# A change to a kernel

A Trainium2 kernel in raw Bass. Each change is traced through the code before it is run; then its result is given, and at the end why.

## The inputs

From the reference program:

~~~python
kernel_name = 'mk_prb_d1_jaxref_r4_63addc'
_drawn_inputs = setup_inputs
def setup_inputs(seed: int=0):
    np.random.seed(seed)
    _w = jnp.asarray
    def _L0_attn_setup():
        import jax, jax.numpy as jnp
        import numpy as np
        N_HEADS = 16
        ROPE_BASE = 10000.0
        def _rope(x):
            B, L, H, Dh = x.shape
            half = Dh // 2
            inv_freq = 1.0 / ROPE_BASE ** (jnp.arange(0, half, dtype=jnp.float32) / half)
            ang = jnp.arange(L, dtype=jnp.float32)[:, None] * inv_freq[None, :]
            cos = jnp.concatenate([jnp.cos(ang), jnp.cos(ang)], axis=-1).astype(x.dtype)
            sin = jnp.concatenate([jnp.sin(ang), jnp.sin(ang)], axis=-1).astype(x.dtype)
            cos = cos[None, :, None, :]
            sin = sin[None, :, None, :]
            x1, x2 = (x[..., :half], x[..., half:])
            rot = jnp.concatenate([-x2, x1], axis=-1)
            return x * cos + rot * sin
        key = jax.random.key(seed)
        k1, k2, k3 = jax.random.split(key, 3)
        B, L, D = (2, 512, 256)
        x = jax.random.normal(k1, (B, L, D), dtype=jnp.float32)
        w_qkv = jax.random.normal(k2, (3 * D, D), dtype=jnp.float32) * D ** (-0.5)
        w_out = jax.random.normal(k3, (D, D), dtype=jnp.float32) * D ** (-0.5)
        return {'x': x, 'w_qkv': w_qkv, 'w_out': w_out}
    _L0_attn_in = _L0_attn_setup()
    def _L0_ffn_setup():
        import jax, jax.numpy as jnp
        import numpy as np
        DIM = 256
        HIDDEN = 768
        SCALE = 1.0 / 127.0
        def _dequant(w_int, dtype):
            return w_int.astype(dtype) * jnp.asarray(SCALE, dtype)
        key = jax.random.key(seed)
        k_x, k_g, k_u, k_d = jax.random.split(key, 4)
        x = jax.random.normal(k_x, (4, 512, DIM), dtype=jnp.float32)
        w_gate = jax.random.randint(k_g, (HIDDEN, DIM), -127, 128, dtype=jnp.int32)
        w_up = jax.random.randint(k_u, (HIDDEN, DIM), -127, 128, dtype=jnp.int32)
        w_down = jax.random.randint(k_d, (DIM, HIDDEN), -127, 128, dtype=jnp.int32)
        return {'x': x, 'w_gate': w_gate, 'w_up': w_up, 'w_down': w_down}
    _L0_ffn_in = _L0_ffn_setup()
    _d = {'L0_attn_x': _L0_attn_in['x'], 'L0_attn_w_qkv': _L0_attn_in['w_qkv'], 'L0_attn_w_out': _L0_attn_in['w_out'], 'L0_ffn_w_gate': _L0_ffn_in['w_gate'], 'L0_ffn_w_up': _L0_ffn_in['w_up'], 'L0_ffn_w_down': _L0_ffn_in['w_down']}
    _x0 = _d['L0_attn_x']
    _d['L0_attn_x'] = jax.random.normal(jax.random.fold_in(jax.random.key(seed), 1), (4, 2048, 256), dtype=_x0.dtype)
    del _x0
    return _d
def setup_inputs(seed=0):
    import zlib
    import numpy as np
    out = dict(_drawn_inputs(seed))
    spreads = {}
    factors = {'L0_attn_w_qkv': 8.0, 'L0_attn_w_out': 8.0}
    for name, (base, spread) in spreads.items():
        noise = np.random.default_rng([zlib.crc32(name.encode()), seed]).standard_normal(out[name].shape)
        drawn = base * np.exp(spread * noise) if base else spread * noise
        out[name] = jnp.asarray(drawn.astype(out[name].dtype))
    for name, factor in factors.items():
        out[name] = (out[name] * factor).astype(out[name].dtype)
    return out
~~~

## The kernel

This version passes the check below. Parts that the changes do not touch are left out, as marked.

~~~python
from contextlib import ExitStack
import concourse.bass as bass
from concourse import mybir
F32 = mybir.dt.float32
BF16 = mybir.dt.bfloat16
F16 = mybir.dt.float16
I32 = mybir.dt.int32
ALU = mybir.AluOpType
ACT = mybir.ActivationFunctionType
AX = mybir.AxisListType
RMAX = bass.bass_isa.ReduceOp.max
P = 128
DH = 16
BANK = 512
TILES = 16
BLK = 4
PARTS = 2
Q_PART = [0, 1, 0]
K_PART = [0, 0, 1]
ROWS = len(Q_PART) * DH
HALF = 64
STAB_PARTS = 3
STAB_STEPS = 5
QK_LOADS = 2 * (2 + 2)
SLOTS = 4
LAG = 3
RING = 3
Y_BUFS = 8
UNROLL = SLOTS * TILES
PRODUCTS = [(0, 0), (0, 1), (1, 0)]
EXACT_PRODUCTS = [(0, 0), (1, 0)]
EPS = 1e-5
QUANT_SCALE = 1.0 / 127.0
X_SCALE = 2.0 ** 11
QK_SCALE = 2.0 ** 3
STAB_ONE = 2.0 ** 15
W_SCALE = 2.0 ** 13
H_SCALE = 2.0 ** 10
EXACT_INT = 2.0 ** 11
EXPONENT = 0x7F800000
TWO_EXPONENTS = float(254 << 23)
def layer_program(nc, x, w_qkv, w_out, w_gate, w_up, w_down, cos_tab, sin_tab, ident_in, out, y_dram, qk_dram, inv_dram):
    TOKENS, D = x.shape
    HID = w_gate.shape[0]
    H = D // DH
    KT = D // P
    HT = HID // P
    NT = TOKENS // P
    NBLK = NT // BLK
    HEADS = (TOKENS // (TILES * P)) * H
    SCALE = float(DH) ** -0.5
    assert D == 256 and KT == 2 and HEADS % SLOTS == 0 and HEADS > H
    x_blocks = x.rearrange("(k t p) d -> k p t d", p=P, t=BLK)
    y_blocks = y_dram.rearrange("(k t p) d -> k p t d", p=P, t=BLK)
    out_blocks = out.rearrange("(k t p) d -> k p t d", p=P, t=BLK)
    keep = ExitStack()
    def sb(stack, name, shape, dt=F32):
        return stack.enter_context(nc.sbuf_tensor(name, shape, dt))
    def sem(name):
        return keep.enter_context(nc.semaphore(name))
    PAIRS = BLK + HT
    PAIR_BANK = [6, 4, 2, 6, 4, 2, 6, 4, 2, 4]
    DOWN_BANK = [6, 7, 2, 3]
    H_BUFS = 4
    PREFIX = 3
    LN_STEPS = 5 + 3 * 4
    N_STAGED = 2 * KT
    ident = sb(keep, "ident", [P, P])
    identh = sb(keep, "identh", [P, P], F16)
    v_space = sb(keep, "v_space", [P, max(NT * D, (3 * D * D + D * D + 5 * HID * D + (3 * D + 2 * HID) * D) // P)])
    v_all = v_space[:, 0:NT * D].rearrange("p (t h d) -> p t h d", h=H, d=DH)
    woT = sb(keep, "woT", [P, KT, D])
    exp_scale = sb(keep, "exp_scale", [P, 2])
    sa = ExitStack()
    WCOLS = 3 * KT * D + 2 * KT * HID
    w16 = sb(sa, "w16", [P, 2, WCOLS], F16)
    o0 = 0
    wqkvT = w16[:, :, o0:o0 + KT * 3 * D].rearrange("p a (k e) -> p a k e", k=KT)
# ... lines 79 to 81 left out
    wuT = w16[:, :, o0:o0 + KT * HID].rearrange("p a (k e) -> p a k e", k=KT)
    wdT = sb(sa, "wdT", [P, 2, HT, D], F16)
    NROW = 3 * D // P + 2 * HT
    largest = sb(sa, "largest", [P, NROW])
# ... lines 86 to 112 left out
    xn = sb(sa, "xn", [P, BLK, D])
    xnT = sb(sa, "xnT", [P, 2, KT, BLK * P], F16)
    rot_c = sb(sa, "rot_c", [P, 2, 2 * D])
    rot_s = sb(sa, "rot_s", [P, 2, 2 * D])
    qk_rot = sb(sa, "qk_rot", [P, BLK, 2 * D])
    parts = sb(sa, "parts", [P, BLK, PARTS, 2 * D], F16)
    staged = sb(sa, "staged", [P, PARTS, 2 * KT, BLK * P], F16)
    silu = sb(sa, "silu", [P, 2, BANK])
    h32 = sb(sa, "h32", [P, H_BUFS, BANK])
    hT = sb(sa, "hT", [P, 2, HT, BLK * P], F16)
    y_blk = sb(sa, "y_blk", [P, BLK, D])
    n0 = 0
    nat = {}
    for nm, rows, cols in (("qkv", 3 * D, D), ("o", D, D), ("d", D, HID), ("gi", HID, D), ("ui", HID, D), ("di", D, HID),
                           ("dT", HID, D)):
        n = rows // P * cols
        nat[nm] = v_space[:, n0:n0 + n]
        if nm.endswith("i"):
            nat[nm] = nat[nm].bitcast(I32)
        nat[nm] = nat[nm].rearrange("p (t c) -> p t c", c=cols)
        n0 += n
    n16 = NROW * D // 2
    nat16 = v_space[:, n0:n0 + 2 * n16].bitcast(F16).rearrange("p (a t c) -> p a t c", a=2, c=D)
    n0 += 2 * n16
    wdT32 = nat["dT"]
    sa.close()
    sB = ExitStack()
    q_op = sb(sB, "q_op", [P, SLOTS, TILES * P], F16)
    k_op = sb(sB, "k_op", [P, SLOTS, TILES * P], F16)
    probs = sb(sB, "probs", [P, 2, TILES * P])
    v_op = sb(sB, "v_op", [P, 2, TILES, 32])
    row_max = sb(sB, "row_max", [P, 2, TILES, 2])
    neg_max = sb(sB, "neg_max", [P, TILES])
    neg_rem = sb(sB, "neg_rem", [P, TILES])
    neg_unit = sb(sB, "neg_unit", [P, TILES])
    zero = sb(sB, "zero", [P, TILES])
    unit = sb(sB, "unit", [P, TILES])
    stab = sb(sB, "stab", [P, P // TILES, TILES], F16)
    stabT = sb(sB, "stabT", [STAB_PARTS * TILES, P], F16)
    acc_sb = sb(sB, "acc_sb", [P, 2, BANK])
    sums = sb(sB, "sums", [P, TILES])
    inv_sum = sb(sB, "inv_sum", [P, TILES])
    inv_rows = sb(sB, "inv_rows", [P, BANK])
    oT_first = sb(sB, "oT_first", [P, KT, TILES * P])
    y_in = sb(sB, "y_in", [P, Y_BUFS, BLK, D])
    sB.close()
    def oT_of(n):
        if n == 0:
            return oT_first[:, :, :]
        return v_space[:, (n - 1) * TILES * D:n * TILES * D].rearrange("p (k n) -> p k n", k=KT)
    psum = keep.enter_context(nc.psum_tensor("psum", [P, 8 * BANK], F32))
    def bank(n, cols=BANK):
        return psum[:, n * BANK:n * BANK + cols]
    wqkv_loaded = sem("wqkv_loaded")
    wgate_loaded = sem("wgate_loaded")
    wup_loaded = sem("wup_loaded")
    wdown_loaded = sem("wdown_loaded")
# ... lines 170 to 194 left out
    hhi_ready = sem("hhi_ready")
    hlo_ready = sem("hlo_ready")
    rope_ready = sem("rope_ready")
    qk_ready = sem("qk_ready")
    part_hi = sem("part_hi")
    parts_ready = sem("parts_ready")
    partsT_full = sem("partsT_full")
    partsT_saved = sem("partsT_saved")
    staged_out = sem("staged_out")
    down_full = sem("down_full")
    y_ready = sem("y_ready")
    y_out = sem("y_out")
    b_const = sem("b_const")
    qk_loaded = [sem(f"qk_loaded{s}") for s in range(SLOTS)]
    stab_loaded = sem("stab_loaded")
    s1_full = sem("s1_full")
    s1_used = sem("s1_used")
    s2_full = sem("s2_full")
    s2_used = sem("s2_used")
    pv_done = sem("pv_done")
    acc_saved = sem("acc_saved")
    v_ready = sem("v_ready")
    max_ready = sem("max_ready")
    stab_step = sem("stab_step")
    sums_moved = sem("sums_moved")
    sum_inv = sem("sum_inv")
    inv_stored = sem("inv_stored")
    inv_spread = sem("inv_spread")
    o_ready = sem("o_ready")
    o_placed = sem("o_placed")
    proj_full = sem("proj_full")
    yin_loaded = [sem(f"yin_loaded{b}") for b in range(Y_BUFS)]
    res_ready = sem("res_ready")
    res_out = [sem(f"res_out{b}") for b in range(Y_BUFS)]
    wt_blocks = [(a, r0 + j, k) for a in range(2) for r0, n in ((0, 3 * D // P), (3 * D // P, HT), (3 * D // P + HT, HT))
                 for k in range(KT) for j in range(n)]
    WG = len(wt_blocks) // 8
    N1 = HEADS * TILES
    FIRST2 = TILES + LAG
    STAB_AT = TILES + 1
    SAVE_AT = FIRST2 + TILES + 1
    INV_AT = SAVE_AT + 6
    STEPS_B = N1 + (INV_AT - TILES) + 1
    STAB_ITEMS = 2
    HEAD_ITEMS = 4 * TILES + STAB_ITEMS
    assert HEAD_ITEMS % RING == 0
    PRO = INV_AT
    BODIES = (N1 - PRO) // UNROLL
    def head_of(g, at):
        h, r = divmod(g - at, TILES)
        return h if r == 0 and 0 <= h < HEADS else None
    def sequence_of(h):
        n = h >> (H.bit_length() - 1)
        if not isinstance(h, int):
            n.max_val = HEADS // H - 1
        return n
    def before(g, at):
        return min(max((g - at + TILES - 1) // TILES, 0), HEADS)
    def items_before(g):
        return 4 * min(max(g - FIRST2, 0), N1) + STAB_ITEMS * before(g, STAB_AT)
    def extra_items(g):
        return STAB_ITEMS * (head_of(g, STAB_AT) is not None)
    def run_steps(eng, step):
        for c in range(PRO):
            step(c, 0)
        if BODIES:
            with eng.Fori(0, BODIES) as i:
                for c in range(PRO, PRO + UNROLL):
                    step(c, i)
        for c in range(PRO + UNROLL * BODIES, STEPS_B):
            step(c, 0)
    MAT_MAX_READY, SCALES_READY, DOWN_SPLIT, LO_MAX_READY = 5, 20, 29, 31
    NQ = 3 * D // P
    NSPLIT = 2 + 2 * HT
    def split_unit(n):
        if n < 2:
            r0, r1 = ((0, 2 * D // P), (2 * D // P, NQ))[n]
            return nat["qkv"][:, r0:r1, :], scale_m[:, n:n + 1], slice(r0, r1)
        n -= 2
        return (nat["gi" if n < HT else "ui"][:, n % HT:n % HT + 1, :], scale_gu[:, n:n + 1],
                slice(NQ + n, NQ + n + 1))
    block = keep.enter_context(nc.Block())
    @block.sync
    def _(sp):
# ... lines 279 to 287 left out
        def load_x(k):
            sp.wait_ge(xn_ready, k)
            sp.dma_start(x_ln[:, :, :], x_blocks[k]).then_inc(x_loaded, 16)
        def block_a(k, left):
            if left >= 2:
                load_x(k + 2)
            sp.wait_ge(partsT_saved, BLK * (k + 1))
            for qg in range(2 * KT):
                dst = qk_dram[qg // KT, :, (qg % KT) * P:(qg % KT + 1) * P, bass.ds(k * (BLK * P), BLK * P)]
                sp.dma_start(dst.rearrange("a r n -> r a n"), staged[:, :, qg, :]).then_inc(staged_out, 16)
            sp.wait_ge(y_ready, BLK * (k + 1))
            sp.dma_start(y_blocks[k], y_blk[:, :, :]).then_inc(y_out, 16)
            if left >= 1:
                sp.dma_start(x_res[:, :, :], x_blocks[k + 1]).then_inc(xres_loaded, 16)
# ... lines 302 to 310 left out
        sp.wait_ge(down_full, BLK * NBLK)
        def load_head(hl, i):
            h = hl + SLOTS * i
            s = hl % SLOTS
            head = (h & (H - 1)) * DH
            tok = sequence_of(h) * (TILES * P)
            src = qk_dram[:, :, bass.ds(head, DH), bass.ds(tok, TILES * P)]
            for r in (0, HALF):
                sp.dma_start(q_op[r:r + 2 * DH, s, :], src[0, 0:2]).then_inc(qk_loaded[s], 16)
                sp.dma_start(k_op[r:r + DH, s, :], src[1, 0]).then_inc(qk_loaded[s], 16)
                sp.dma_start(q_op[r + 2 * DH:r + 3 * DH, s, :], src[0, 0]).then_inc(qk_loaded[s], 16)
                sp.dma_start(k_op[r + DH:r + 3 * DH, s, :], src[1, 0:2]).then_inc(qk_loaded[s], 16)
        def load_stab(hl, i):
            h = hl + SLOTS * i
            g = TILES * hl + STAB_AT
            sp.wait_ge(s2_used, items_before(g) + STAB_ITEMS + HEAD_ITEMS * SLOTS * i)
            for r in (0, HALF):
                dst = q_op[r + ROWS:r + ROWS + STAB_PARTS, hl % SLOTS, :].rearrange("a (t n) -> a t n", t=TILES)
                sp.dma_start(dst, stabT[:, :]).then_inc(stab_loaded, 16)
        def place_output(h):
# ... lines 331 to 338 left out
            for j in range(4):
                sp.dma_start(inv_rows[32 * j:32 * j + DH, :],
                             inv_dram[:, j * BANK:(j + 1) * BANK].to_broadcast([DH, BANK])).then_inc(inv_spread, 16)
            sp.wait_ge(o_ready, h + 1)
            row = m * DH % P
# ... lines 344 to 346 left out
        def load_y(k):
            b, r = k % Y_BUFS, k // Y_BUFS
            if r >= 1:
                sp.wait_ge(res_out[b], 16 * r)
            sp.dma_start(y_in[:, b], y_blocks[k]).then_inc(yin_loaded[b], 16)
        def store_out(k):
            sp.wait_ge(res_ready, 2 * (k + 1))
            sp.dma_start(out_blocks[k], y_in[:, k % Y_BUFS]).then_inc(res_out[k % Y_BUFS], 16)
# ... lines 355 to 367 left out
        STORED_EARLY = 4
# ... lines 369 to 380 left out
    def _(pe):
        def turn_x(k, first):
            pe.wait_ge(xn_ready, k + 1)
            if not first:
                pe.wait_ge(partsT_saved, BLK * k)
            for c in range(KT):
                for t in range(BLK):
                    mm = pe.transpose(bank(c)[:, t * P:(t + 1) * P], xn[:, t, c * P:(c + 1) * P], ident[:, :])
                mm.then_inc(xT_full, 1)
# ... lines 390 to 418 left out
        def block_a(k, last, ffn_products):
# ... lines 420 to 444 left out
            for j in range(HT):
# ... lines 446 to 452 left out
                if 1 <= j <= BLK:
# ... lines 454 to 461 left out
                    for n in range(PARTS * 2 * KT):
                        a, qg = divmod(n, 2 * KT)
                        mm = pe.transpose(turned[:, n * P:(n + 1) * P], parts[:, t, a, qg * P:(qg + 1) * P], identh[:, :])
                    mm.then_inc(partsT_full, 1)
            if not last:
                turn_x(k + 1, False)
            def down(t, hidden):
                for j in hidden:
                    for n, (hp, wp) in enumerate(ffn_products):
                        mm = pe.matmul(bank(DOWN_BANK[t], D), hT[:, hp, j, t * P:(t + 1) * P], wdT[:, wp, j, :],
                                       start=(j == 0 and n == 0), stop=(j == HT - 1 and n == len(ffn_products) - 1))
                return mm
            for n in (HT - 2, HT - 1, HT):
                pe.wait_ge(hhi_ready, HT * k + n)
# ... lines 476 to 478 left out
                for t in range(PREFIX):
                    mm = down(t, range(HT - 2) if n == HT - 2 else [n - 1])
                    if n == HT:
                        mm.then_inc(down_full, 1)
            for t in range(PREFIX, BLK):
                down(t, range(HT)).then_inc(down_full, 1)
        def blocks_a(ffn_products):
            block_a(0, False, ffn_products)
            with pe.Fori(1, NBLK - 1) as k:
                block_a(k, False, ffn_products)
            block_a(NBLK - 1, True, ffn_products)
        pe.wait_ge(lo_bits_ready, 1)
        lo_bits = pe.value_load(lo_max[0:1, 2, 0:1].bitcast(I32))
# ... lines 492 to 496 left out
        pe.wait_ge(y_ready, BLK * NBLK)
        pe.wait_ge(partsT_saved, BLK * NBLK)
        def project(q):
            k, t = divmod(q, BLK)
            if q == 0:
                pe.wait_ge(s1_used, 2 * N1)
            if t == 0:
                pe.wait_ge(o_placed, 64 * H * (k // BLK + 1))
            if k >= 2 and t % 2 == 0:
                pe.wait_ge(res_ready, 2 * (k - 2) + t // 2 + 1)
            tok = k % BLK * BLK + t
            for c in range(KT):
                mm = pe.matmul(psum[:, 2 * (k % 2) * BANK + t * D:2 * (k % 2) * BANK + (t + 1) * D],
                               oT_of(k // BLK)[:, c, tok * P:(tok + 1) * P], woT[:, c, :], start=(c == 0), stop=(c == KT - 1))
            if t % 2 == 1:
                mm.then_inc(proj_full, 1)
        def max_half(c, i, half):
            hl, t = divmod(c, TILES)
            if t == 0 and half == 0:
                pe.wait_ge(qk_loaded[hl % SLOTS], 16 * QK_LOADS * (hl // SLOTS + 1 + i))
            n = 2 * c + half
            if n >= 2:
                pe.wait_ge(s1_used, n - 1 + 2 * UNROLL * i)
            s = hl % SLOTS
            for j in range(2):
                cols = (2 * half + j) * BANK
                r = HALF * j
                mm = pe.matmul(bank(2 * half + j), q_op[r:r + ROWS, s, t * P:(t + 1) * P], k_op[r:r + ROWS, s, cols:cols + BANK],
                               start=True, stop=True)
            mm.then_inc(s1_full, 1)
        def step(c, i):
            item = items_before(c)
            def take_bank(item):
                if item >= RING:
                    pe.wait_ge(s2_used, item - RING + 1 + HEAD_ITEMS * SLOTS * i)
                return 4 + item % RING
            if c < N1:
                max_half(c, i, 0)
            h = head_of(c, STAB_AT)
            if h is not None:
                pe.wait_ge(stab_step, STAB_STEPS * (h + 1 + SLOTS * i))
                b = take_bank(item)
                pe.transpose(bank(b).bitcast(F16)[:, 0:P], stab[:, :, :].rearrange("p a t -> p (a t)"),
                             identh[:, :]).then_inc(s2_full, STAB_ITEMS)
                item += STAB_ITEMS
            g2 = c - FIRST2
            def weigh_v(g3):
                if 0 <= g3 < N1:
                    h, t = divmod(g3, TILES)
                    if t == 0:
                        pe.wait_ge(v_ready, h + 1 + SLOTS * i)
                        if h >= 1:
                            pe.wait_ge(acc_saved, h + SLOTS * i)
                    pe.wait_ge(s2_used, items_before(c - 1) + extra_items(c - 1) + 4 + HEAD_ITEMS * SLOTS * i)
                    for j in range(4):
                        mm = pe.matmul(bank(7)[32 * j:32 * j + 32, :], v_op[:, h % 2, t, :], probs[:, g3 % 2, j * BANK:(j + 1) * BANK],
                                       start=(t == 0), stop=(t == TILES - 1), tile_position=(0, 32 * j))
                    mm.then_inc(pv_done, 1)
            for j in range(4):
                if j == 2 and c < N1:
                    max_half(c, i, 1)
                if j == 3:
                    weigh_v(g2 - 1)
                if 0 <= g2 < N1:
                    h, t = divmod(g2, TILES)
                    if t == 0 and j == 0:
                        pe.wait_ge(stab_loaded, 32 * (h + 1 + SLOTS * i))
                    b = take_bank(item)
                    r = HALF * (j % 2)
                    e = r + ROWS + STAB_PARTS
                    pe.matmul(bank(b), k_op[r:e, h % SLOTS, t * P:(t + 1) * P], q_op[r:e, h % SLOTS, j * BANK:(j + 1) * BANK],
                              start=True, stop=True).then_inc(s2_full, 1)
                    item += 1
            if c > N1:
                project(c - N1 - 1)
        run_steps(pe, step)
        for q in range(STEPS_B - N1 - 1, NBLK * BLK):
            project(q)
    @block.scalar
    def _(act):
        def x_hi(k):
            for c in range(KT):
                act.wait_ge(xT_full, KT * k + c + 1)
                nc.scalar.activation(xnT[:, 0, c, :], bank(c), ACT.Copy, scale=X_SCALE).then_inc(xT_saved, 1)
        x_hi(0)
        act.wait_ge(prep, SCALES_READY)
        for n in range(NSPLIT):
            src, sc, rows = split_unit(n)
            nc.scalar.activation(nat16[:, 0, rows, :], src, ACT.Copy, scale=sc).then_inc(hi_ready, 1)
        act.wait_ge(wd_full, 1)
        nc.scalar.activation(woT[:, :, :].rearrange("p k e -> p (k e)"), bank(0), ACT.Copy).then_inc(wd_saved, 1)
        act.wait_ge(wd_full, 2)
        for j in range(HT):
            nc.scalar.activation(wdT32[:, j, :], psum[:, BANK + j * D:BANK + (j + 1) * D], ACT.Copy,
                                 scale=h_inv[:, j:j + 1]).then_inc(wd_saved, 1)
        w_flat = w16[:, :, :].rearrange("p a n -> p (a n)")
        for grp in range(WG):
            act.wait_ge(wt_full, grp + 1)
            nc.scalar.activation(w_flat[:, grp * 8 * P:(grp + 1) * 8 * P], bank(4 + grp % 4).bitcast(F16),
                                 ACT.Copy).then_inc(wt_saved, 1)
        def h_hi(k, j):
            act.wait_ge(pair_used, PAIRS * k + BLK + j + 1)
            nc.scalar.activation(hT[:, 0, j, :], h32[:, j % H_BUFS, :], ACT.Copy).then_inc(hhi_ready, 1)
        def hi_part(k, t):
            act.wait_ge(qk_ready, BLK * k + t + 1)
            if not (isinstance(k, int) and k == 0):
                act.wait_ge(partsT_full, BLK * k)
            nc.scalar.activation(parts[:, t, 0, :], qk_rot[:, t, :], ACT.Copy).then_inc(part_hi, 1)
        def block_a(k, last):
            for t in range(BLK):
                hi_part(k, t)
            for j in range(HT):
                act.wait_ge(pair_full, PAIRS * k + BLK + j + 1)
                nc.scalar.activation(silu[:, j % 2, :], bank(PAIR_BANK[BLK + j]), ACT.Silu,
                                     scale=gate_fix[:, j:j + 1]).then_inc(silu_ready, 1)
                if 1 <= j <= BLK:
                    t = j - 1
                    if t == 0 and not (isinstance(k, int) and k == 0):
                        act.wait_ge(staged_out, 16 * N_STAGED * k)
                    act.wait_ge(partsT_full, BLK * k + t + 1)
                    nc.scalar.activation(staged[:, :, :, t * P:(t + 1) * P],
                                         bank(0).bitcast(F16).rearrange("p (a q n) -> p a q n", a=PARTS, q=2 * KT),
                                         ACT.Copy).then_inc(partsT_saved, 1)
                    h_hi(k, j - 1)
                if j >= BLK:
                    h_hi(k, j)
            if not last:
                x_hi(k + 1)
        block_a(0, False)
        with act.Fori(1, NBLK - 1) as k:
            block_a(k, False)
        block_a(NBLK - 1, True)
        act.wait_ge(down_full, BLK * NBLK)
        act.wait_ge(y_ready, BLK * NBLK)
        act.wait_ge(y_out, 16 * NBLK)
        act.wait_ge(staged_out, 16 * N_STAGED * NBLK)
        act.wait_ge(prep, SCALES_READY)
        to_score = act.alloc_register("to_score")
        act.reg_load(to_score, exp_scale[0:1, 1:2].bitcast(I32))
        def step(c, i):
            item = items_before(c)
            def arrived(item, n=1):
                act.wait_ge(s2_full, item + n + HEAD_ITEMS * SLOTS * i)
                return 4 + item % RING
            h = head_of(c, SAVE_AT)
            if h is not None:
                act.wait_ge(pv_done, TILES * (h + 1 + SLOTS * i))
                if h >= 2:
                    act.wait_ge(o_placed, 64 * (h - 1 + SLOTS * i))
                nc.scalar.activation(acc_sb[:, h % 2, :], bank(7), ACT.Copy).then_inc(acc_saved, 1)
            h = head_of(c, STAB_AT)
            if h is not None:
                if h >= 1:
                    act.wait_ge(stab_loaded, 32 * (h + SLOTS * i))
                b = arrived(item, STAB_ITEMS)
                nc.scalar.activation(stabT[:, :], bank(b).bitcast(F16)[0:STAB_PARTS * TILES, 0:P], ACT.Copy).then_inc(s2_used, STAB_ITEMS)
                item += STAB_ITEMS
            g2 = c - FIRST2
            if 0 <= g2 < N1:
                if g2 >= 2:
                    act.wait_ge(pv_done, g2 - 1 + UNROLL * i)
                for j in range(4):
                    b = arrived(item)
                    nc.scalar.activation(probs[:, g2 % 2, j * BANK:(j + 1) * BANK], bank(b), ACT.Exp,
                                         scale=to_score).then_inc(s2_used, 1)
                    item += 1
        run_steps(act, step)
    @block.gpsimd
    def _(pool):
        pool.wait_ge(ident_loaded, 16)
        nc.gpsimd.tensor_copy(identh[:, :], ident[:, :]).then_inc(identh_ready, 1)
        pool.wait_ge(wdown_loaded, 16)
        nc.gpsimd.tensor_copy(nat["d"], nat["di"]).then_inc(down_float, 1)
        pool.wait_ge(prep, MAT_MAX_READY)
        pool.wait_ge(identh_ready, 1)
        pool.wait_ge(down_float, 1)
        nc.gpsimd.partition_all_reduce(mat_max[:, 1, :], mat_max[:, 0, :], P, RMAX).then_inc(mat_reduced, 1)
        pool.wait_ge(down_ready, 1)
        pool.wait_ge(mat_reduced, 1)
        nc.gpsimd.partition_all_reduce(down_max[:, 1, :], down_max[:, 0, :], P, RMAX).then_inc(mat_reduced, 1)
        pool.wait_ge(prep, LO_MAX_READY)
        pool.wait_ge(mat_reduced, 2)
        nc.gpsimd.partition_all_reduce(lo_max[:, 2, 0:1], lo_max[:, 1, 0:1], P, RMAX).then_inc(lo_bits_ready, 1)
        def qk_sum(k, t):
            pool.wait_ge(rope_ready, BLK * k + t + 1)
            if not (isinstance(k, int) and k == 0):
                pool.wait_ge(parts_ready, BLK * (k - 1) + t + 1)
            nc.gpsimd.tensor_tensor(qk_rot[:, t, :], rot_c[:, t % 2, :], rot_s[:, t % 2, :],
                                    ALU.add).then_inc(qk_ready, 1)
        def lo_part(k, t):
            pool.wait_ge(part_hi, BLK * k + t + 1)
            nc.gpsimd.tensor_tensor(parts[:, t, 1, :], qk_rot[:, t, :], parts[:, t, 0, :],
                                    ALU.subtract).then_inc(parts_ready, 1)
        def h_lo(k, j):
            pool.wait_ge(hhi_ready, HT * k + j + 1)
            nc.gpsimd.tensor_tensor(hT[:, 1, j, :], h32[:, j % H_BUFS, :], hT[:, 0, j, :], ALU.subtract).then_inc(hlo_ready, 1)
        def block_a(k):
            qk_sum(k, 0)
# ... lines 695 to 711 left out
        pool.wait_ge(staged_out, 16 * N_STAGED * NBLK)
        nc.gpsimd.memset(k_op[32:HALF, :, :], STAB_ONE).then_inc(b_const, 1)
        pool.wait_ge(b_const, 1)
        nc.gpsimd.memset(k_op[HALF + 32:P, :, :], STAB_ONE).then_inc(b_const, 1)
        pool.wait_ge(b_const, 2)
        nc.gpsimd.memset(v_op[:, :, :, DH:32], 1.0).then_inc(b_const, 1)
        pool.wait_ge(b_const, 3)
        nc.gpsimd.memset(inv_rows[:, :], 0.0).then_inc(b_const, 1)
        pool.wait_ge(b_const, 4)
        nc.gpsimd.memset(stab[:, :, :], 0.0).then_inc(b_const, 1)
        pool.wait_ge(b_const, 5)
        nc.gpsimd.memset(zero[:, :], 0.0).then_inc(b_const, 1)
        pool.wait_ge(b_const, 6)
        nc.gpsimd.memset(unit[:, :], 1.0 / STAB_ONE).then_inc(b_const, 1)
        pool.wait_ge(b_const, 7)
        def split_max(h, first):
            n = STAB_STEPS * h
            pool.wait_ge(max_ready, h + 1)
            nc.gpsimd.tensor_tensor(neg_unit[:, :], neg_max[:, :], unit[:, :], ALU.mult).then_inc(stab_step, 1)
            if not first:
                pool.wait_ge(stab_loaded, 32 * h)
            pool.wait_ge(stab_step, n + 1)
            nc.gpsimd.tensor_tensor(stab[:, 0, :], neg_unit[:, :], zero[:, :], ALU.add).then_inc(stab_step, 1)
            pool.wait_ge(stab_step, n + 2)
            nc.gpsimd.tensor_tensor(neg_rem[:, :], neg_unit[:, :], stab[:, 0, :], ALU.subtract).then_inc(stab_step, 1)
            pool.wait_ge(stab_step, n + 3)
            nc.gpsimd.tensor_tensor(stab[:, 1, :], neg_rem[:, :], zero[:, :], ALU.add).then_inc(stab_step, 1)
            pool.wait_ge(stab_step, n + 4)
            nc.gpsimd.tensor_tensor(stab[:, 2, :], neg_rem[:, :], stab[:, 1, :], ALU.subtract).then_inc(stab_step, 1)
        def copy_v(h):
            if h >= 2:
                pool.wait_ge(pv_done, TILES * (h - 1))
            n, m = divmod(h, H)
            src = v_all[:, n * TILES:(n + 1) * TILES, m:m + 1, :].rearrange("p t a d -> p t (a d)")
            nc.gpsimd.tensor_copy(v_op[:, h % 2, :, 0:DH], src).then_inc(v_ready, 1)
        def divide(h):
            u = h % 2
            pool.wait_ge(acc_saved, h + 1)
            pool.wait_ge(inv_spread, 64 * (h + 1))
            nc.gpsimd.tensor_tensor(acc_sb[:, u, :], acc_sb[:, u, :], inv_rows[:, :], ALU.mult).then_inc(o_ready, 1)
        for h in range(HEADS):
            copy_v(h)
            split_max(h, h == 0)
            if h >= 1:
                divide(h - 1)
        divide(HEADS - 1)
    @block.vector
    def _(dve):
        def row_stats(k):
            dve.wait_ge(x_loaded, 16 * (k + 1))
            for t in range(BLK):
                ins = nc.vector.bn_stats(stats[:, t, :], x_ln[:, t, :])
            ins.then_inc(ln_step, 1)
            dve.wait_ge(ln_step, LN_STEPS * k + 1)
        def ln_steps(k, n):
            count = [LN_STEPS * k + n]
            def done(ins):
                count[0] = count[0] + 1
                ins.then_inc(ln_step, 1)
            def wait():
                dve.wait_ge(ln_step, count[0])
            return done, wait
        def ln_seed(k):
            done, wait = ln_steps(k, 1)
            for t in range(BLK):
                ins = nc.vector.bn_aggr(mv[:, t, :], stats[:, t, :])
            done(ins)
            wait()
            done(nc.vector.tensor_scalar(ve[:, :], mv[:, :, 1], EPS, None, ALU.add))
            wait()
            done(nc.vector.tensor_scalar(seed[:, :], ve[:, :].bitcast(I32), 1, None, ALU.logical_shift_right))
            wait()
            done(nc.vector.tensor_scalar(rs[:, 0, :].bitcast(I32), seed[:, :], -1.0, float(0x5F3759DF), ALU.mult, ALU.add))
            wait()
        def ln_newton(k, r):
            done, wait = ln_steps(k, 5 + 4 * r)
            done(nc.vector.tensor_tensor(nt_a[:, r, :], rs[:, r, :], rs[:, r, :], ALU.mult))
            wait()
            done(nc.vector.tensor_tensor(nt_b[:, r, :], nt_a[:, r, :], ve[:, :], ALU.mult))
            wait()
            done(nc.vector.tensor_scalar(nt_a[:, r, :], nt_b[:, r, :], -0.5, 1.5, ALU.mult, ALU.add))
            wait()
            done(nc.vector.tensor_tensor(rs[:, r + 1, :], rs[:, r, :], nt_a[:, r, :], ALU.mult))
            wait()
        def normalise(k, first):
            if not first:
                dve.wait_ge(xT_full, KT * k)
            for t in range(BLK):
                ins = nc.vector.tensor_scalar(xn[:, t, :], x_ln[:, t, :], mv[:, t, 0:1], rs[:, 3, t:t + 1],
                                              ALU.subtract, ALU.mult)
            ins.then_inc(xn_ready, 1)
        def x_lo(k, c):
            dve.wait_ge(xT_saved, KT * k + c + 1)
            nc.vector.scalar_tensor_tensor(xnT[:, 1, c, :], bank(c), X_SCALE, xnT[:, 0, c, :], ALU.mult,
                                           ALU.subtract).then_inc(xlo_ready, 1)
        row_stats(0)
        ln_seed(0)
        for r in range(3):
            ln_newton(0, r)
        normalise(0, True)
        count = [0]
        def step_done(ins):
            count[0] += 1
            ins.then_inc(prep, 1)
        def wait_prep():
            dve.wait_ge(prep, count[0])
        def powers(dst_pow, dst_inv, src):
            step_done(nc.vector.tensor_scalar(dst_pow.bitcast(I32), src.bitcast(I32), EXPONENT, None, ALU.bitwise_and))
            wait_prep()
            step_done(nc.vector.tensor_scalar(dst_inv.bitcast(I32), dst_pow.bitcast(I32), -1.0, TWO_EXPONENTS, ALU.mult, ALU.add))
# ... lines 822 to 865 left out
        dve.wait_ge(wd_saved, 1 + HT)
        nc.vector.tensor_reduce(down_max[:, 0, :], wdT32, AX.XY, ALU.max, apply_absolute_value=True).then_inc(down_ready, 1)
        dve.wait_ge(mat_reduced, 2)
        step_done(nc.vector.tensor_scalar(down_max[:, 2, :], down_max[:, 1, :], 1e-30, None, ALU.max))
# ... lines 870 to 884 left out
        def rope(k, t):
# ... lines 886 to 888 left out
            G = 2 * H
# ... lines 890 to 894 left out
            HF = DH // 2
# ... lines 896 to 903 left out
            nc.vector.tensor_scalar(v_all[:, bass.ds(tile, 1), :, :].rearrange("p a h d -> p (a h d)"), bank(b, D), fix_m[:, 1:2],
                                    None, ALU.mult).then_inc(pair_used, 1)
        def gate_up(k, j):
            dve.wait_ge(silu_ready, HT * k + j + 1)
            dve.wait_ge(pair_full, PAIRS * k + BLK + j + 1)
            if j >= H_BUFS:
                dve.wait_ge(hlo_ready, HT * k + j - H_BUFS + 1)
            elif not (isinstance(k, int) and k == 0):
                dve.wait_ge(hlo_ready, HT * k)
            nc.vector.scalar_tensor_tensor(h32[:, j % H_BUFS, :], bank(PAIR_BANK[BLK + j] + 1), h_fix[:, j:j + 1], silu[:, j % 2, :],
                                           ALU.mult, ALU.mult).then_inc(pair_used, 1)
        def add_x(k, t):
            dve.wait_ge(down_full, BLK * k + t + 1)
            if t == 0:
                dve.wait_ge(xres_loaded, 16 * (k + 1))
                if not (isinstance(k, int) and k == 0):
                    dve.wait_ge(y_out, 16 * k)
            nc.vector.scalar_tensor_tensor(y_blk[:, t, :], bank(DOWN_BANK[t], D), fix_m[:, 2:3], x_res[:, t, :], ALU.mult,
                                           ALU.add).then_inc(y_ready, 1)
        def block_a(k, left):
            for t in range(BLK):
# ... lines 925 to 933 left out
            if left >= 1:
                normalise(k + 1, False)
            gate_up(k, 3)
            gate_up(k, 4)
# ... lines 938 to 963 left out
        dve.wait_ge(b_const, 7)
        def add_y(half):
            k, u = divmod(half, 2)
            b = k % Y_BUFS
            if u == 0:
                dve.wait_ge(yin_loaded[b], 16 * (k // Y_BUFS + 1))
            dve.wait_ge(proj_full, half + 1)
            nc.vector.tensor_tensor(y_in[:, b, 2 * u:2 * u + 2, :], bank(2 * (k % 2) + u).rearrange("p (t d) -> p t d", t=2),
                                    y_in[:, b, 2 * u:2 * u + 2, :], ALU.add).then_inc(res_ready, 1)
        def step(c, i):
            hl, t = divmod(c, TILES)
            h = head_of(c, TILES)
            if h is not None:
                dve.wait_ge(s1_used, 2 * TILES * (h + 1 + SLOTS * i))
                if h >= 1:
                    dve.wait_ge(stab_step, STAB_STEPS * (h + SLOTS * i))
                nc.vector.tensor_reduce(neg_max[:, :], row_max[:, h % 2, :, :], AX.X, ALU.max, negate=True).then_inc(max_ready, 1)
            h = head_of(c, INV_AT)
            if h is not None:
                dve.wait_ge(sums_moved, 64 * (h + 1 + SLOTS * i))
                if h >= 1:
                    dve.wait_ge(inv_stored, 16 * (h + SLOTS * i))
                nc.vector.reciprocal(inv_sum[:, :], sums[:, :]).then_inc(sum_inv, 1)
            if c < N1:
                for half in range(2):
                    dve.wait_ge(s1_full, 2 * c + half + 1 + 2 * UNROLL * i)
                    nc.vector.tensor_reduce(row_max[:, hl % 2, t, half:half + 1], psum[:, 2 * half * BANK:(2 * half + 2) * BANK],
                                            AX.X, ALU.max).then_inc(s1_used, 1)
            if c > N1 and (c - N1) % 2 == 0:
                add_y((c - N1) // 2 - 1)
        run_steps(dve, step)
        for half in range((STEPS_B - N1 - 1) // 2, 2 * NBLK):
            add_y(half)
    keep.close()
def kernel(**inputs):
    import numpy as np
    import concourse.bacc as bacc
    from concourse.bass_utils import run_bass_kernel_spmd
    xs = np.ascontiguousarray(inputs["L0_attn_x"])
    nb, L, D = xs.shape
    n_tok = nb * L
    half = DH // 2
    inv_freq = (np.float32(1.0) / np.power(np.float32(10000.0), np.arange(half, dtype=np.float32) / np.float32(half))).astype(np.float32)
    ang = np.arange(L, dtype=np.float32)[:, None] * inv_freq[None, :]
    cos, sin = np.cos(ang).astype(np.float32), np.sin(ang).astype(np.float32)
    unit = np.float32(QK_SCALE / (X_SCALE * W_SCALE))
    cos, sin = cos * unit, sin * unit
    cos = np.tile(cos, (nb, 1)).reshape(n_tok // P, P, half).transpose(1, 0, 2)
    sin = np.tile(np.concatenate([-sin, sin], axis=1), (nb, 1)).reshape(n_tok // P, P, DH).transpose(1, 0, 2)
    arrays = {
        "in_x": xs.reshape(n_tok, D),
        "in_w_qkv": np.ascontiguousarray(inputs["L0_attn_w_qkv"]),
        "in_w_out": np.ascontiguousarray(inputs["L0_attn_w_out"]),
        "in_w_gate": np.ascontiguousarray(inputs["L0_ffn_w_gate"]),
        "in_w_up": np.ascontiguousarray(inputs["L0_ffn_w_up"]),
# ... lines 1019 to 1022 left out
    }
    nc = bacc.Bacc("TRN2", target_bir_lowering=False, num_devices=1)
    ins = [nc.dram_tensor(n, a.shape, mybir.dt.from_np(a.dtype), kind="ExternalInput").ap() for n, a in arrays.items()]
    out = nc.dram_tensor("out_y", (n_tok, D), F32, kind="ExternalOutput").ap()
    y_dram = nc.dram_tensor("y_dram", (n_tok, D), F32, kind="Internal").ap()
    qk_dram = nc.dram_tensor("qk_dram", (2, PARTS, D, n_tok), F16, kind="Internal").ap()
    inv_dram = nc.dram_tensor("inv_dram", (1, L), F32, kind="Internal").ap()
    layer_program(nc, *ins, out, y_dram, qk_dram, inv_dram)
    r = run_bass_kernel_spmd(nc, [arrays], core_ids=[0])
    return r.results[0]["out_y"].reshape(nb, L, D)
~~~

## The check

Each version is built for the chip and then run in the instruction-level simulator with its race detector on. The run must end, and the outputs must be finite and agree with the reference within bounds. A version can fail by a data race, a semaphore race, a deadlock, NaN or inf, wrong values, a read of memory that it has not written, or a refusal by the build. The simulator fills memory that was never written with NaN and refuses most reads of bytes that still belong to an earlier tile. The race detector takes semaphore waits and drains, with what follows from them, as order. Queue order serves between TensorE's matmuls and transposes, except in the row-tile case below; on another engine it does not order a compute instruction's write after an earlier compute instruction's read, whatever the distance. It also counts as data races, when nothing orders them, two engines on one PSUM bank and 32-partition quadrant, reads included; two matmuls from different row tiles of one tiling mode into one bank and quadrant; and two Pool instructions in which different Q7 cores both read or both write the same 16 partitions, the cores being counted from each operand's start partition. A wait on an engine's compute instruction covers its earlier compute instructions. Most reads of SBUF or PSUM bytes last written under another tensor's name are refused, padding included.

## Change 1, to the kernel above

~~~diff
--- before.py
+++ after.py
@@ -26,6 +26,9 @@
 LAG = 3
 RING = 3
 Y_BUFS = 8
+LOWEST = -3.0e38
+DIFF_EVERY = 4
+DIFF_AT = 3
 UNROLL = SLOTS * TILES
 PRODUCTS = [(0, 0), (0, 1), (1, 0)]
 EXACT_PRODUCTS = [(0, 0), (1, 0)]
@@ -142,6 +145,8 @@
     probs = sb(sB, "probs", [P, 2, TILES * P])
     v_op = sb(sB, "v_op", [P, 2, TILES, 32])
     row_max = sb(sB, "row_max", [P, 2, TILES, 2])
+    k_neg = sb(sB, "k_neg", [P, 2, 2, BANK], F16)
+    over = sb(sB, "over", [P, 2, BANK])
     neg_max = sb(sB, "neg_max", [P, TILES])
     neg_rem = sb(sB, "neg_rem", [P, TILES])
     neg_unit = sb(sB, "neg_unit", [P, TILES])
@@ -216,6 +221,9 @@
     v_ready = sem("v_ready")
     max_ready = sem("max_ready")
     stab_step = sem("stab_step")
+    neg_ready = sem("neg_ready")
+    diff_full = sem("diff_full")
+    over_ready = sem("over_ready")
     sums_moved = sem("sums_moved")
     sum_inv = sem("sum_inv")
     inv_stored = sem("inv_stored")
@@ -248,6 +256,19 @@
         if not isinstance(h, int):
             n.max_val = HEADS // H - 1
         return n
+    DIFFS = TILES // DIFF_EVERY
+    def diff_of(c, half):
+        h, t = divmod(c, TILES)
+        if h == 0:
+            return 2 * c + half
+        if half == 1 and t % DIFF_EVERY == DIFF_AT and c < N1:
+            return 2 * TILES + DIFFS * (h - 1) + t // DIFF_EVERY
+        return None
+    def half_of(d):
+        if d < 2 * TILES:
+            return d
+        h, n = divmod(d - 2 * TILES, DIFFS)
+        return 2 * (TILES * (h + 1) + DIFF_EVERY * n + DIFF_AT) + 1
     def before(g, at):
         return min(max((g - at + TILES - 1) // TILES, 0), HEADS)
     def items_before(g):
@@ -518,6 +539,16 @@
             if n >= 2:
                 pe.wait_ge(s1_used, n - 1 + 2 * UNROLL * i)
             s = hl % SLOTS
+            if diff_of(c, half) is not None:
+                pe.wait_ge(neg_ready, hl + 1 + SLOTS * i)
+                a = 2 * half * BANK
+                q_tile = q_op[HALF:HALF + ROWS, s, t * P:(t + 1) * P]
+                pe.matmul(bank(2 * half + 1), q_tile, k_op[HALF:HALF + ROWS, s, a + BANK:a + 2 * BANK], start=True, stop=False)
+                pe.matmul(bank(2 * half + 1), q_tile, k_neg[HALF:HALF + ROWS, hl % 2, half, :],
+                          start=False, stop=True).then_inc(diff_full, 1)
+                pe.matmul(bank(2 * half), q_op[0:ROWS, s, t * P:(t + 1) * P], k_op[0:ROWS, s, a:a + BANK],
+                          start=True, stop=True).then_inc(s1_full, 1)
+                return
             for j in range(2):
                 cols = (2 * half + j) * BANK
                 r = HALF * j
@@ -635,6 +666,14 @@
         act.reg_load(to_score, exp_scale[0:1, 1:2].bitcast(I32))
         def step(c, i):
             item = items_before(c)
+            def positive_part(half):
+                d = diff_of(c, half)
+                if d is None:
+                    return
+                if d >= 2:
+                    act.wait_ge(s1_used, half_of(d - 2) + 1 + 2 * UNROLL * i)
+                act.wait_ge(diff_full, d + 1 + DIFFS * SLOTS * i)
+                nc.scalar.activation(over[:, d % 2, :], bank(2 * half + 1), ACT.Relu).then_inc(over_ready, 1)
             def arrived(item, n=1):
                 act.wait_ge(s2_full, item + n + HEAD_ITEMS * SLOTS * i)
                 return 4 + item % RING
@@ -651,11 +690,14 @@
                 b = arrived(item, STAB_ITEMS)
                 nc.scalar.activation(stabT[:, :], bank(b).bitcast(F16)[0:STAB_PARTS * TILES, 0:P], ACT.Copy).then_inc(s2_used, STAB_ITEMS)
                 item += STAB_ITEMS
+            positive_part(0)
             g2 = c - FIRST2
-            if 0 <= g2 < N1:
-                if g2 >= 2:
-                    act.wait_ge(pv_done, g2 - 1 + UNROLL * i)
-                for j in range(4):
+            if 2 <= g2 < N1:
+                act.wait_ge(pv_done, g2 - 1 + UNROLL * i)
+            for j in range(4):
+                if j == 2:
+                    positive_part(1)
+                if 0 <= g2 < N1:
                     b = arrived(item)
                     nc.scalar.activation(probs[:, g2 % 2, j * BANK:(j + 1) * BANK], bank(b), ACT.Exp,
                                          scale=to_score).then_inc(s2_used, 1)
@@ -749,8 +791,19 @@
             pool.wait_ge(acc_saved, h + 1)
             pool.wait_ge(inv_spread, 64 * (h + 1))
             nc.gpsimd.tensor_tensor(acc_sb[:, u, :], acc_sb[:, u, :], inv_rows[:, :], ALU.mult).then_inc(o_ready, 1)
+        def negate(h):
+            pool.wait_ge(qk_loaded[h % SLOTS], 16 * QK_LOADS * (h // SLOTS + 1))
+            if h >= 2:
+                pool.wait_ge(s1_full, 2 * TILES * (h - 1))
+            halves = k_op[HALF:P, h % SLOTS, :].rearrange("p (a b n) -> p a b n", a=2, b=2)
+            first = 0 if h == 0 else 1
+            nc.gpsimd.tensor_scalar(k_neg[HALF:P, h % 2, first:2, :], halves[:, first:2, 0, :], -1.0, None,
+                                    ALU.mult).then_inc(neg_ready, 1)
+        negate(0)
         for h in range(HEADS):
             copy_v(h)
+            if h + 1 < HEADS:
+                negate(h + 1)
             split_max(h, h == 0)
             if h >= 1:
                 divide(h - 1)
@@ -986,12 +1039,19 @@
                 nc.vector.reciprocal(inv_sum[:, :], sums[:, :]).then_inc(sum_inv, 1)
             if c < N1:
                 for half in range(2):
+                    d = diff_of(c, half)
                     dve.wait_ge(s1_full, 2 * c + half + 1 + 2 * UNROLL * i)
+                    if d is not None:
+                        dve.wait_ge(over_ready, d + 1 + DIFFS * SLOTS * i)
+                        nc.vector.tensor_tensor_reduce(over[:, d % 2, :], bank(2 * half), over[:, d % 2, :], 1.0, LOWEST,
+                                                       ALU.add, ALU.max, row_max[:, hl % 2, t, half:half + 1]).then_inc(s1_used, 1)
+                        continue
                     nc.vector.tensor_reduce(row_max[:, hl % 2, t, half:half + 1], psum[:, 2 * half * BANK:(2 * half + 2) * BANK],
                                             AX.X, ALU.max).then_inc(s1_used, 1)
             if c > N1 and (c - N1) % 2 == 0:
                 add_y((c - N1) // 2 - 1)
-        run_steps(dve, step)
+        for c in range(STEPS_B):
+            step(c, 0)
         for half in range((STEPS_B - N1 - 1) // 2, 2 * NBLK):
             add_y(half)
     keep.close()
~~~

### Trace

1. Hunks in order.
- Constants `LOWEST`, `DIFF_EVERY = 4`, `DIFF_AT = 3`.
- `sB` gains `k_neg` [P,2,2,512] F16 and `over` [P,2,512] F32; later tensors move up 8 KiB.
- Semaphores `neg_ready`, `diff_full`, `over_ready`.
- `DIFFS = 4`, `diff_of`, `half_of`.
- PE `max_half`: two matmuls into `bank(2*half+1)` (rows 64..111), one into `bank(2*half)` (rows 0..47).
- ACT: Relu from `bank(2*half+1)` into `over[:, d % 2]`; exp loop regrouped.
- Pool: `negate(h)` reads `k_op[HALF:P]`, writes `k_neg[HALF:P]`.
- DVE: `tensor_tensor_reduce` on `bank(2*half)` and `over`; loop fully unrolled.

2. Numbers. TOKENS 8192, HEADS 64, N1 1024, FIRST2 19, STAB_AT 17, SAVE_AT 36, INV_AT = PRO = 42, UNROLL 64, BODIES 982 // 64 = 15. The loop covers c = 42..105 (hl 2..6); the tail covers 1002..1050. Head 0 never lies in the loop.

3. Counts. Head 0 gives d = 0..31. c=19 gives d=32, c=43 gives 32+4+2 = 38, c=1023 gives 32+248+3 = 283, checked: 4·62 = 248, 32+248+3 = 283. Total 32+63·4 = 284 increments, so the last wait of 284 is met. One loop trip holds 16 diffs, matching `DIFFS * SLOTS * i`, and d%2 and hl%2 keep their parity. `half_of(d-2)` in the loop: d=38 gives `half_of(36)` = 2·35+1 = 71, head 2; a shift of 16 in d is 128 halves, `2 * UNROLL`. At c≥1024 `diff_of` returns None. `s1_full` still rises once per half. The counts agree.

4. Values. The odd bank holds q·(kB − kA), with `halves[:, a, 0, :]` = columns 2a·512.., equal to `a = 2*half*BANK`. A + relu(B − A) = max(A, B), up to fp32 rounding. `neg_max` is only a stabiliser that cancels in the division by the sums, so the error is harmless. For h≥1 only `half == 1` is used, and `first = 1` writes that slot.

5. Banks. The third matmul is another row tile, but into another bank. ACT reads the odd bank after `diff_full`, which covers both of its matmuls. DVE reads the even bank after `s1_full`. PE reuses the pair after `s1_used >= n - 1`; that DVE instruction waited on `over_ready`, which orders ACT's read too. `project(0)` waits for `s1_used >= 2 * N1`. No bank has two engines at once.

6. `over`. ACT's write d waits for `s1_used >= half_of(d-2)+1`, the DVE instruction that last read and wrote slot d%2. At d=32: `half_of(30)` = 30, wait 31, right. The first writes, d=0 and 1, follow ACT's end-of-phase waits `down_full`, `y_ready`, `y_out`, `staged_out`, so aliased phase A bytes are done. ACT writes all 128×512 before DVE reads.

7. `k_neg`. Written on partitions 64..127 before PE reads 64..111, through `neg_ready >= hl+1+4i`. Is the overwrite safe? `negate(h)` waits `s1_full >= 32(h-1)`, the last matmul of head h−2, which covers the earlier `k_neg` read. In head 0 both slots are written. This closes.

8. `negate` reading `k_op[64:128]`. Rows 64..111 come from `load_head`, ordered by `qk_loaded[h % 4] >= 128(h//4+1)`. Rows 112..127 come from `memset(k_op[HALF + 32:P], STAB_ONE)`, ordered by `pool.wait_ge(b_const, 7)`, so they are written and finite in F16 (−32768). Can the DMA for head h+4 overwrite the slot during the read? The calls of `load_head` and their waits are left out. Slot reuse must already follow all of PE's score matmuls of head h, the last of which come after PE's wait `neg_ready >= h+1` at its first diff (c=16h+3, or c=0 in head 0), so any such wait also orders Pool's read. `qk_loaded[s]` gains a second waiter with the same value as PE's; the next increments follow the same chain.

9. Pool against Pool. The check counts cores from each operand's start partition. `negate` starts at 64 for both operands, so cores 0..3 serve 64..127, the same in every call. Does another Pool instruction read those bytes with other cores? `k_op` is otherwise touched on Pool only by the memsets, one starting at 96, and these are ordered by `b_const`. `k_neg` has no other Pool user. `copy_v`, `split_max` and `divide` touch other tensors, as they did beside the 16-partition-offset memsets. Consecutive negates into one slot are separated by the `s1_full` wait, which follows `neg_ready`. No conflict on the same bytes is found.

10. Deadlock. Pool order: `negate(0)`, then `copy_v(h)`, `negate(h+1)`, `split_max(h)`, `divide(h-1)`.
- `copy_v(h)` needs `pv_done >= 16(h-1)`, from `weigh_v(g2-1)` at c = 16h−17+20 = 16h+3, at j==3.
- `negate(h+1)` needs `s1_full >= 32h`, from c=16h−1, and PE needs it at c=16(h+1)+3.
- At c=16h+3, j==2, PE needs `neg_ready >= h+1`, issued in Pool iteration h−1, behind `copy_v(h-1)` (step 16h−13) and `divide(h-3)`. All lie earlier.
- `split_max(h)` needs `max_ready` at c=16h+16, and PE waits for it at 16h+17.
- New edge: `negate(h+1)` needs `qk_loaded` of head h+1 before `split_max(h)`. PE already needs that load at c=16(h+1), before its `stab_step` wait at 16h+17, so the edge adds no cycle. SP's order is left out, but `load_stab(h)` depends on PE passing c=16h+16 already.

11. ACT against PE. In head 0, `positive_part(0)` needs PE's half 0 at c, which needs `s1_used >= 2c-1`, hence ACT's relu from step c−1. At c=19, ACT runs exp j=0,1, then the relu, then j=2,3. PE at j=2 runs `max_half(c,i,1)` before `take_bank`. j=2 waits for item−3 (an earlier step), and j=3 waits for j=0 of this step, which is done. ACT's wait on `s1_used` refers to a half 8 steps back. DVE's earlier waits (`sums_moved`, `stab_step`) belong to earlier steps. No cycle forms.

12. DVE unrolling. `step(c, 0)` over 0..1050 gives the same absolute counts as PE's `c + 64i`; for example head 6 at i=1 gives `max_ready` order unchanged. No wait was removed. ACT's `2 <= g2 < N1` equals the old nested test.

13. Legality. `tensor_tensor_reduce` has one PSUM tensor input and one SBUF input; the Trainium skill, "PSUM — Partial Sum Buffer", allows VectorE at most one tensor input from PSUM. Output and second input coincide exactly. The signature is not printed, and the Trainium skill does not say whether the max accumulator with a seed is accepted. It was moved out of `Fori`, with constant operands. Pool's operands are SBUF only. `row_max` is read after `s1_used >= 32(h+1)`, the increment of the reducing instruction at t=15, half 1. Space: `sB` is about 95 KiB, beside 64 KiB of `v_space`, far from the limit. Three more semaphores fit within the 256 on the core, of which some are reserved. Relu is in every table set, so the exp stream needs no other function set.

14. Weighing. Counts, bank use, the reuse of `over` and `k_neg`, and the wait graph apart from SP's part all close on printed lines. The riskiest new access is Pool's read of `k_op[HALF:P]` against the DMAs, closed by `pool.wait_ge(qk_loaded[h % SLOTS], ...)` and PE's `neg_ready` wait. The residual risks are a refusal of `tensor_tensor_reduce`, a Pool core conflict, and the moved `sB` aliasing against phase A waits that are left out. The forecast is a pass.

Verdict before the run: it passes the check (chance of passing: 69 in 100).

### Result

The version failed with a data race.

~~~text
RaceCondition: Serialization hazard (Pool instruction with Q7 core 0 reading SBUF partitions 64-79 then Pool instruction with Q7 core 4 reading SBUF partitions 64-79): the earlier instruction is Pool instruction #227 and engine Pool is only synchronized with Pool instructions through #226 when the current instruction issues; two Q7 cores both reading, or both writing, the same 16 SBUF partitions at the same time can corrupt data and hang the Pool engine (seen on trn2 hardware). Make the Pool engine wait for the earlier instruction's completion before it issues the current one.
Earlier instruction:
I-9737 :  PL TensorScalarPtr wait:S[qk_loaded0]>=128 out=[dt.float16@k_neg_set+131072:[[2048, 64], [1, 1024]]] in=[dt.float16@k_op_set+524288:[[8192, 64], [1024, 2], [1, 512]], -1] op0=AluOpType.mult reverse0=False op1=AluOpType.bypass reverse1=False apply_transpose=False is_tensor_scalar_addr=False is_scalar_tensor_tensor=False is_tensor_tensor_scan=False negate_second_output=False  update:S[neg_ready]++1
Current instruction:
I-9738 :  PL TensorCopy out=[dt.float32@v_op_set:[[1024, 128], [32, 16], [1, 16]]] in=[dt.float32@v_space_set:[[16384, 128], [256, 16], [1, 16]]]  update:S[v_ready]++1
~~~

## Trying a fix

Pool instruction #227 is negate(0): its operands start at partition 64, so Q7 core 0 reads 64-79. The next instruction, copy_v(0), starts at partition 0, so core 4 reads those partitions. At the current instruction, Pool is synchronized only through #226. The tensors differ, but the hazard concerns cores and partitions, not bytes. The change's unfenced `negate(0)` call set it off. The same slip stands in the loop, on both sides: copy_v(h) before `negate(h + 1)`, and that call before split_max(h). A repair by ordering needs a completion wait, or an explicit drain, on each side. `neg_ready` serves after every call; `v_ready` at h + 1 serves before each loop call and covers earlier Pool work. Negate(0) already follows `b_const` 7. Widening the operands to 128 partitions would also align cores, but adds reads and writes of unused rows; waits only add order.

~~~diff
--- before.py
+++ after.py
@@ -800,8 +800,10 @@
             nc.gpsimd.tensor_scalar(k_neg[HALF:P, h % 2, first:2, :], halves[:, first:2, 0, :], -1.0, None,
                                     ALU.mult).then_inc(neg_ready, 1)
+            pool.wait_ge(neg_ready, h + 1)
         negate(0)
         for h in range(HEADS):
             copy_v(h)
             if h + 1 < HEADS:
+                pool.wait_ge(v_ready, h + 1)
                 negate(h + 1)
             split_max(h, h == 0)
~~~

Each of the 64 negations raises `neg_ready` once, so h + 1 is its own completion; copy_v(h) likewise raises `v_ready` to h + 1. Both waits name work issued earlier on Pool, so they add no cycle with another engine. The remaining full-width Pool instructions start at partition 0 and keep matching cores. The remaining risk is a second fault the early stop hid, in the reduction, the left-out load waits or the values. A pass is likely. Chance of passing: 83 in 100.

The patched version passed the check.

The pass confirms that ordering Pool's completions clears the race; the patched version was not run on a chip. It cures the fault: both instructions of each mixed pair are now ordered by completion. It gives up overlap between Q7 cores on both sides of the negations. No run tested the wait on `v_ready` alone. Starting both operands of `negate` at partition 0, over all 128 partitions so that PE's rows 64..111 of `k_neg` are still written, would likely mend it as well.

## Why change 1 failed

The deciding rule comes from the statement of the check: cores are counted from each operand's start partition, and the tensors need not be the same. Before the change, the memsets with an offset start were each followed by a wait on `b_const`, and the attention loop's Pool operands all started at partition 0.

On a chip, the message reports corruption and hangs on trn2. The Trainium skill, "GPSIMD Engine Reference", agrees that consecutive Pool instructions are no barrier between cores.

The trace in hindsight. Step 9 went wrong. It found the mapping, "cores 0..3 serve 64..127", then asked "Does another Pool instruction read those bytes with other cores?" and closed on "`copy_v`, `split_max` and `divide` touch other tensors". It assumed that the rule concerns bytes; the check says "the same 16 partitions".

The appeal to "the 16-partition-offset memsets" was false as well: they start at 32 and 96, and a `b_const` wait follows each. The patched version also fences the pairs inside the loop; no run tested those alone. Step 14 listed "a Pool core conflict" only as a residual risk.

Step 13's "about 95 KiB" for `sB` is low: the large tensors add up to 114 KiB, which still fits. Step 11's "a half 8 steps back" holds only from c=23 on: in head 0 the half lies one step back, and at c=19 four steps back; no cycle follows from this.

To carry over. When a change adds a Pool compute instruction, or moves the start partition of one, compare its core-to-partition mapping with that of the Pool instructions before and after it, whatever tensors they touch. Under this check, where different cores both read or both write the same 16 partitions, the earlier instruction's completion must be ordered before the later one, by a wait or an explicit drain or by what follows from other waits and drains; a common start partition avoids the case.
